# A change to a kernel

A Trainium2 kernel in raw Bass. Each change is traced through the code before it is run; then its result is given, and at the end why.

## The inputs

From the reference program:

~~~python
kernel_name = 'mk_seq_preln_d1_jaxref_r8_426b5c'
~~~

The reference program's inputs, by name, type and shape:

~~~text
L0_attn_x: float32 [4, 1024, 128]
L0_attn_Wq: float32 [128, 768]
L0_attn_Wk: float32 [128, 768]
L0_attn_Wv: float32 [128, 192]
L0_attn_Wb: float32 [128, 6]
L0_attn_Wa: float32 [128, 6]
L0_attn_A_log: float32 [6]
L0_attn_dt_bias: float32 [6]
L0_attn_conv_q: float32 [768, 4]
L0_attn_conv_k: float32 [768, 4]
L0_attn_conv_v: float32 [192, 4]
L0_attn_Wg: float32 [128, 192]
L0_attn_norm_w: float32 [32]
L0_attn_Wo: float32 [192, 128]
L0_ffn_Wqkv: float32 [6, 128, 3072]
L0_ffn_q_scale: float32 [6, 64]
L0_ffn_k_scale: float32 [6, 64]
L0_ffn_Wo: float32 [6, 1024, 128]
L0_ffn_ln_g: float32 [6, 128]
L0_ffn_ln_b: float32 [6, 128]
L0_ffn_W1: float32 [6, 128, 682]
L0_ffn_b1: float32 [6, 682]
L0_ffn_W2: float32 [6, 341, 128]
L0_ffn_b2: float32 [6, 128]
~~~

## The kernel

This version passes the check below. Parts that the changes do not touch are left out, as marked.

~~~python
from contextlib import ExitStack
import numpy as np
import concourse.bass as bass
from concourse import mybir
ALU = mybir.AluOpType
ACT = mybir.ActivationFunctionType
AX = mybir.AxisListType
F32 = mybir.dt.float32
BF16 = mybir.dt.bfloat16
P = 128
NB = 4
L = 1024
NT = L // P
C = NB * P
EPS = 1e-5
H1, DV, KS = 6, 32, 4
VD = H1 * DV
NQK = 2 * H1
NCH = NQK + 2
# ... lines 20 to 26 stand in the diff
FF = 341
FC = 3
FROWS = [P, P, FF - 2 * P]
# ... lines 30 to 33 left out
LN_EXP = "natural_log_exp_and_others"
# ... lines 35 to 43 left out
HU, UP = HEADS // 2, NP2 // 2
UNITS = 2 * NT * DEPTH
# ... lines 46 to 48 left out
ROTS = 8
NIT = UNITS * UP
LEAD = 6
FIRST, LAST = -LEAD, NIT + 8
VDMA = 16 * 2 * 2 * NW
M_ID, M_LE, M_GT, M_MEAN, M_ONES, M_HEADS, M_OFF = 0, 1, 2, 3, 4, 5, 6
NM = M_OFF + 2 * LEVELS
def linker(eng, sem):
    count = [0]
    def link(ins):
        count[0] += 1
        ins.then_inc(sem, 1)
        eng.wait_ge(sem, count[0])
# ... lines 62 to 64 left out
def along(ap, m):
    return ap.unsqueeze(2).to_broadcast([ap.shape[0], ap.shape[1], m])
def blocks(ap, n=NB):
    return ap.rearrange("p (b n) -> p b n", b=n)
def build(nc, x, w1, conv, wo1, rows1, masks, key_mask, rot, weights, out, x1_dram):
    with ExitStack() as whole:
        def names(*words):
            return [whole.enter_context(nc.semaphore(w)) for w in words]
        def sbuf(ctx, name, shape, dt=F32):
            return ctx.enter_context(nc.sbuf_tensor(name, shape, dt))
# ... lines 75 to 79 left out
        ident = msk[:, M_ID, :]
        ones = msk[:, M_ONES, :]
        C_EPS, C_L2, C_QSC, C_ZERO, C_NORM, C_NSC = range(6)
        def c(i):
            return cst[:, i:i + 1]
# ... lines 85 to 91 left out
def delta_layer(nc, sbuf, names, p, y, msk, ident, ones, cst, c, cols, load_done, init_done,
                x, w1, conv, wo1, rows1, masks, x1_dram):
    C_EPS, C_L2, C_QSC, C_ZERO, C_NORM, C_NSC = cols
    le, gt, mean_m = msk[:, M_LE, :], msk[:, M_GT, :], msk[:, M_MEAN, :]
    with ExitStack() as ctx:
        def sb(name, shape, dt=F32):
            return sbuf(ctx, name, shape, dt)
        w = sb("w1s", [P, NQK * P + VD + GW])
        cw = sb("cw", [P, NCH, KS])
        wo = sb("wo1s", [P, 2, P])
        rows = sb("rows", [P, 2 * H1 + DV])
# ... lines 103 to 118 stand in the diff
        t24 = sb("t24", [P, 12, NB, H1])
        ex = sb("ex", [P, 3, NB, H1])
# ... lines 121 to 125 left out
        tmp = sb("tmp", [P, 2, NB, P])
        kt = sb("kt", [P, 2, NB, P])
        tt = sb("tt", [P, 2, NB, P])
        tr = sb("tr", [P, 2, NB, P])
        p1 = sb("p1", [P, 2, NB, P])
        pm = sb("pm", [P, 4, NB, P])
# ... lines 132 to 146 stand in the diff
         sq_ready, ss_ready, rn_ready, qk_ready, front_ready, tail_kept, tap_ready, ln_done,
         conv_step) = names(
            "x_loaded", "x_turned", "xt_ready", "mean_ready", "xc_ready", "lnsq_ready", "var_ready",
# ... lines 150 to 163 left out
        with nc.Block() as block:
            @block.sync
            def _(sp):
                for dst, src in ((w[:], w1), (cw[:], conv), (wo[:], wo1), (msk[:], masks),
                                 (rows[:], rows1.partition_broadcast(P))):
                    sp.dma_start(dst, src).then_inc(load_done, 16)
                sp.wait_ge(load_done, 5 * 16)
            @block.vector
            def _(v):
                for i, value in ((C_EPS, EPS), (C_L2, 1e-12), (C_QSC, -0.5 * float(np.log(P))),
                                 (C_ZERO, 0.0), (C_NORM, 1e-24 * 2.0 ** LN_SHIFT),
# ... lines 175 to 182 stand in the diff
                v.tensor_scalar(neg_a[:], neg_a[:], -1.0, None, ALU.mult).then_inc(init_done, 1)
                v.wait_ge(init_done, 3)
            @block.scalar
            def _(a):
                a.wait_ge(load_done, 5 * 16)
                a.wait_ge(init_done, 1)
                a.activation(neg_a[:], rows[:, 0:H1], ACT.Exp).then_inc(init_done, 1)
                a.wait_ge(init_done, 3)
# ... lines 191 to 197 stand in the diff
                    if ahead:
                        sp.dma_start(xin[:], x[:, (t + 1) * P:(t + 2) * P, :].rearrange("b p d -> p b d"))\
                            .then_inc(x_loaded, 16)
# ... lines 201 to 228 stand in the diff
                        pe.matmul(p[6], wo[:, 0, :], ot[:, 0, :], start=True, stop=False)
                        pe.matmul(p[6], wo[0:VD - P, 1, :], ot[0:VD - P, 1, :], start=False, stop=True)\
# ... lines 231 to 270 stand in the diff
                        last = pe.transpose(at_b[:, P:VD], act_qkv[0:VD - P, NQK + 1, b * P:(b + 1) * P],
                                            ident[0:VD - P, 0:VD - P])
                    last.then_inc(v_turned, 1)
                    def norms(chunks):
                        for n in chunks:
                            pe.wait_ge(sq_ready, n + 1)
                            if n >= 2:
                                pe.wait_ge(ln_done, n - 1)
# ... lines 279 to 303 left out
                    def turn_k(h):
                        pe.wait_ge(at_ready, h + 1)
                        for b in range(NB):
# ... lines 307 to 313 stand in the diff
                    g = t24[:, 0, :, :].rearrange("p b h -> p (b h)")
                    for i, m in enumerate((le, gt, ones)):
# ... lines 316 to 321 left out
                    pe.wait_ge(qk_ready, NQK)
                    products(0)
                    decay(1)
                    products(1)
                    for h in range(2):
# ... lines 327 to 332 stand in the diff
                            n = [pair * 2 * (LEVELS - 1) + 2 * (i - 1) + x + 1 for x in range(2)]
                            for x in range(2):
# ... lines 335 to 341 left out
                                last.then_inc(p1_ready, 1)
                            if pair + 1 < H1 // 2 and 1 <= i <= 4:
# ... lines 344 to 356 stand in the diff
                                    pe.wait_ge(u_taken, 2 * pair - 1 + x)
# ... lines 358 to 364 stand in the diff
                                                     tt[:, x, b, :], start=True, stop=True)
                                last.then_inc(delta_ready, 1)
# ... lines 367 to 375 left out
                            for x in range(2):
                                turn_a(2 * pair + 2 + x)
# ... lines 378 to 383 stand in the diff
                            last.then_inc(u_ready, 1)
                        for x, h in enumerate(heads):
                            pe.wait_ge(u_taken, h + 1)
                            pe.wait_ge(kt_ready, h + 1)
# ... lines 388 to 397 left out
                @block.scalar
                def _(a):
# ... lines 400 to 415 stand in the diff
                        a.activation(om[:, 2, :], om[:, 1, :], ACT.Exp, scale=-0.5).then_inc(ostd_ready, 1)
                    def take_o():
# ... lines 418 to 429 stand in the diff
                            square(LAST_LN)
# ... lines 431 to 475 stand in the diff
                    def decays(h):
                        a.wait_ge(decay_ready, h + 1)
# ... lines 478 to 480 left out
                        a.activation(gam[:, h % 2, :, :], blocks(p[7]), ACT.Exp).then_inc(decay_exp, 1)
                    def take_at(h):
                        a.wait_ge(a_turned, h + 1)
                        if h >= 2:
                            a.wait_ge(ao_ready, (h // 2) * 2 * (LEVELS - 1))
                        a.activation(at[:, h % 2, :, :], blocks(p[6 + h % 2]), ACT.Copy).then_inc(at_ready, 1)
                    def take_kt(h):
                        a.wait_ge(ktok_ready, h + 1)
                        a.activation(kt[:, h % 2, :, :], blocks(p[6 + h % 2]), ACT.Copy).then_inc(kt_ready, 1)
                    a.wait_ge(v_turned, 1)
                    for i in range(2):
# ... lines 492 to 497 stand in the diff
                            if n >= 2:
                                a.wait_ge(rn_ready, n - 1)
                            a.activation(lg[:, n % 2, :], p[n % 2], ACT.Ln, bias=c(C_L2)).then_inc(ln_done, 1)
                        if n >= 1:
                            m = n - 1
                            a.wait_ge(ln_done, m + 1)
                            if m >= 2:
                                a.wait_ge(qk_ready, m - 1)
                            a.activation(rs[:, m % 2, :], lg[:, m % 2, :], ACT.Exp, scale=-0.5,
                                         bias=c(C_QSC) if m < H1 else c(C_ZERO)).then_inc(rn_ready, 1)
# ... lines 508 to 517 left out
                    for pair in range(H1 // 2):
                        more = pair + 1 < H1 // 2
                        for i in range(1, LEVELS):
                            for x in range(2):
                                n = pair * 2 * (LEVELS - 1) + 2 * (i - 1) + x + 1
                                a.wait_ge(p1_ready, n)
# ... lines 524 to 536 stand in the diff
                            for x in range(2):
# ... lines 538 to 546 stand in the diff
                            g.wait_ge(conv_ready, n - PRE + 1)
                        g.tensor_copy(src[:, :, 0:KS - 1], tail[0:m, n, :, :]).then_inc(front_ready, 1)
# ... lines 549 to 555 stand in the diff
                            g.wait_ge(ss_ready, n - 1)
                        g.tensor_tensor(sq[:, n % 2, :], act_qkv[:, n, :], act_qkv[:, n, :], ALU.mult)\
                            .then_inc(sq_ready, 1)
                    for pair in range(H1 // 2):
                        for i in range(1, LEVELS):
                            for x in range(2):
# ... lines 562 to 565 left out
                                    g.wait_ge(p1_ready, n - 4)
# ... lines 567 to 572 stand in the diff
                    link = linker(v, dve_step)
# ... lines 574 to 640 stand in the diff
                        src = p[4 + i][:, 0:2 * GW].rearrange("p (b n) -> p b n", b=2)
                        link(v.tensor_copy(ba[:, 2 * i:2 * i + 2, :], src[:, :, VD:GW]))
# ... lines 643 to 646 left out
                    for dst, src in ((NB_ABS, beta), (ND_ABS, dec)):
                        link(v.tensor_scalar(T, src, -1.0, None, ALU.mult))
# ... lines 649 to 654 stand in the diff
                    link(v.tensor_tensor(BETA, S1, E_BM, ALU.mult))
                    link(v.tensor_scalar(T, E_D, 2.0, None, ALU.add))
# ... lines 657 to 667 left out
                    def masked_decay(h):
                        if h >= 2:
                            v.wait_ge(decay_ready, h - 1)
                        for b in range(NB):
                            ins = v.tensor_scalar(gm[:, h % 2, b, :], gt, t24[:, 0, b, h:h + 1], None, ALU.mult)
# ... lines 673 to 680 stand in the diff
                             qk_ready, n + 1)
                    def weigh(h):
# ... lines 683 to 691 left out
                        for b in range(NB):
                            ins = v.scalar_tensor_tensor(am[:, x, b, :], p[6][:, b * P:(b + 1) * P],
                                                         t24[:, 1, b, h:h + 1], gam[:, x, b, :],
                                                         ALU.mult, ALU.mult)
                        ins.then_inc(a_ready, 1)
                        v.tensor_tensor(pm[:, h % 4, :, :], pm[:, h % 4, :, :], blocks(p[7]), ALU.mult)\
                            .then_inc(pm_ready, 1)
                    def first_t(h):
# ... lines 700 to 703 left out
                        if h >= 2:
                            v.wait_ge(p1_ready, h // 2 * 2 * (LEVELS - 1) - 1 + x)
# ... lines 706 to 720 left out
                    for pair in range(H1 // 2):
                        heads = (2 * pair, 2 * pair + 1)
                        more = pair + 1 < H1 // 2
# ... lines 724 to 726 left out
                        for i in range(1, LEVELS):
# ... lines 728 to 730 left out
                            for x, h in enumerate(heads):
                                n = pair * 2 * (LEVELS - 1) + 2 * (i - 1) + x + 1
# ... lines 733 to 739 stand in the diff
                                else:
                                    v.tensor_tensor(tt[:, x, :, :], tt[:, x, :, :], blocks(p[3 * x + 2]),
# ... lines 742 to 753 stand in the diff
                            link(v.tensor_tensor(r1[:, x, 0, :, :], ks, along(ex[:, 0, :, h], DV), ALU.mult))
                            v.tensor_tensor(o2[:, x, :, :], qs, along(ex[:, 0, :, h], DV), ALU.mult)
                            link(v.tensor_tensor(r1[:, x, 1, :, :], vt[:, :, h * DV:(h + 1) * DV],
                                                 r1[:, x, 0, :, :], ALU.subtract))
                            v.tensor_tensor(r1[:, x, 2, :, :], r1[:, x, 1, :, :], along(t24[:, 1, :, h], DV),
                                            ALU.mult).then_inc(r_ready, 1)
                        for x, h in enumerate(heads):
# ... lines 761 to 763 left out
                            v.tensor_tensor(u[:, x, 1, :, :], ups, along(ex[:, 1, :, h], DV),
                                            ALU.mult).then_inc(u_taken, 1)
# ... lines 766 to 768 left out
                        for x, h in enumerate(heads):
# ... lines 770 to 774 left out
                            v.tensor_tensor(state[:, h, :, :], state[:, h, :, :],
                                            blocks(p[3 * x + 2][:, P:2 * P]), ALU.add).then_inc(s_ready, 1)
                            v.wait_ge(s_ready, h + 1)
            nc.all_engine_barrier(sems_to_clear=range(first, x1_stored.num + 1))
# ... lines 779 to 789 left out
def local_layers(nc, sbuf, names, p, banks, y, msk, ident, c, cols, key_mask, rot, weights):
    C_EPS, C_ZERO, C_NORM, C_NSC = cols
    mean_m = msk[:, M_MEAN, :]
# ... lines 793 to 796 left out
    with ExitStack() as ctx:
        def sb(name, shape, dt=F32):
            return sbuf(ctx, name, shape, dt)
# ... lines 800 to 813 left out
        rs = sb("rs2", [P, 2, NB, HU])
# ... lines 815 to 817 left out
        ot = sb("ot2", [P, 3, C])
# ... lines 819 to 822 left out
        xc = sb("xc2", [P, C])
# ... lines 824 to 866 left out
        with nc.Block() as block:
# ... lines 868 to 874 left out
            def _(v):
# ... lines 876 to 878 left out
                v.tensor_copy(idb[:], ident).then_inc(init_ready, 1)
                v.wait_ge(w_init, 48)
                v.tensor_copy(kmask[:].rearrange("p t n -> p (t n)"), sq[:, 0, :]).then_inc(init_ready, 1)
                v.tensor_tensor(tabs[:].rearrange("p t i d -> p t (i d)"),
                                tabs[:].rearrange("p t i d -> p t (i d)"),
                                over_batches(w[:, W_S:W_S + 4 * DH], NT), ALU.mult).then_inc(init_ready, 1)
# ... lines 885 to 888 left out
        def all_layers():
            with nc.Block(no_gpsimd_drain=True) as block:
                @block.sync
                def _(sp):
                    for U in range(UNITS):
# ... lines 894 to 900 left out
                        for i in range(2):
# ... lines 902 to 905 left out
                            for x in range(2):
                                src = v_tok[:, slot, :, x * UP:(x + 1) * UP, :].rearrange("p b h d -> p b (h d)")
# ... lines 908 to 952 left out
                    def project(g, n):
                        U, i = item(g, n)
                        t, h, kind, b = U // 2, U % 2, i // 4, i % 4
                        use = a_use["x", g, n]
                        if i == 0:
                            pe.wait_ge(xs_ready, 2 * t + 2)
                            if U >= LU and U % LU < 2:
                                pe.wait_ge(wq_loaded, 32 * (U // LU - 1) + 16 * (U % LU + 1))
                        bank_free(use)
                        at = (W_K, W_Q, W_V)[kind] + h * 512
                        pe.matmul(a_bank(use), xs[:, t % 2, b * P:(b + 1) * P], w[:, at:at + 512],
                                  start=True, stop=True).then_inc(a_done, 1)
# ... lines 965 to 1026 left out
                    def output(g):
                        j = g % NP2
                        pe.wait_ge(t_taken, t_use["att", g] + 1)
                        layer, i = g // (NP2 * NT), g % (NP2 * NT)
                        if layer and i in (0, 4):
                            pe.wait_ge(wo_loaded, 32 * (layer - 1) + 16 * (i // 4 + 1))
                        if j == 0 and g:
                            pe.wait_ge(res_done, g // 8)
                        pe.matmul(out_bank, w[:, W_O + j * P:W_O + (j + 1) * P], ot[:, g % 3, :],
                                  start=(j == 0), stop=(j == NP2 - 1)).then_inc(o_done, 1)
# ... lines 1037 to 1089 left out
                    def square(g, n):
                        U, i = item(g, n)
                        use = a_use["x", g, n]
                        a.wait_ge(a_done, use + 1)
                        if i < 8:
                            r = U * 8 + i
                            if r >= 2:
                                a.wait_ge(red_done, r - 1)
                            a.activation(sq[:, r % 2, :], a_bank(use), ACT.Square).then_inc(sq_done, 1)
                        else:
                            b = i - 8
                            W = U - 2 if b < 2 else U - 1
                            if W >= 0:
                                a.wait_ge(vd[W % 2], VDMA * (W // 2 + 1))
                            a.activation(v_tok[:, (2 * U + b // 2) % 3, b % 2, :, 0:DH],
                                         a_bank(use).rearrange("p (h d) -> p h d", h=HU), ACT.Copy)\
                                .then_inc(a_free[use % 2], 1)
# ... lines 1107 to 1369 left out
        x1 = sbuf(ctx, "x1f", [P, NB, P])
# ... lines 1371 to 1419 left out
    base = ((half + np.float32(0.4 * DH)) / np.float32(1.4 * DH)).astype(np.float64)
    scale = base[None, :] ** ((pos - L // 2) / (WIN // 2))[:, None].astype(np.float64)
# ... lines 1422 to 1436 left out
    conv = rows(np.concatenate([a["conv_q"], a["conv_k"], a["conv_v"]]), NCH).reshape(P, NCH, KS)
# ... lines 1438 to 1458 left out
    x1_dram = nc.dram_tensor("x1_dram", (P, NB, L), F32, kind="Internal").ap()
# ... lines 1460 to 1469 left out
~~~

## The check

Each version is built for the chip and then run in the instruction-level simulator with its race detector on. The run must end, and the outputs must be finite and agree with the reference within bounds. A version can fail by a data race, a semaphore race, a deadlock, NaN or inf, wrong values, a read of memory that it has not written, or a refusal by the build. The simulator fills memory that was never written with NaN and refuses most reads of bytes that still belong to an earlier tile.

## Change 1, to the kernel above

~~~diff
--- before.py
+++ after.py
@@ -20,7 +20,7 @@
 GW = VD + 2 * H1
 LEVELS = 7
 ATANH_TERMS = 9
-PRE = 4
+PRE = 2
 DEPTH, HEADS, DH, WIN = 6, 16, 64, 32
 INNER = HEADS * DH
 NP2 = HEADS // 2
@@ -103,16 +103,15 @@
         neg_a = sb("neg_a", [P, H1])
         pre = sb("pre", [P, PRE, NB, KS - 1 + P])
         tail = sb("tail", [P, NCH, NB, KS - 1])
-        act_qkv = sb("act_qkv", [P, NCH, C])
+        acts = sb("acts", [P, 2, NCH, C])
         state = sb("state", [P, H1, NB, DV])
         xin = sb("xin", [P, NB, P])
-        xt = sb("xt", [P, 2, C])
+        xt = sb("xt", [P, 3, C])
         xc = sb("xc", [P, C])
         xn = sb("xn", [P, C])
         sq = sb("sq", [P, 2, C])
         lg = sb("lg", [P, 2, C])
         rs = sb("rs", [P, 2, C])
-        cv = sb("cv", [P, PRE, C])
         vt = sb("vt", [P, NB, VD])
         sg = sb("sg", [P, 2, NB, VD])
         ba = sb("ba", [P, NB, 2 * H1])
@@ -132,15 +131,13 @@
         ao = sb("ao", [P, 4, NB, P])
         r1 = sb("r1", [P, 2, 3, NB, DV])
         u = sb("u", [P, 2, 2, NB, DV])
-        o = sb("o", [P, NB, VD])
+        os = sb("os", [P, 2, NB, VD])
         o2 = sb("o2", [P, 2, NB, DV])
         ot = sb("ot", [P, 2, C])
-        osq = sb("osq", [P, NB, VD])
+        osq = tmp[:].rearrange("p x b n -> p (x b n)")[:, 0:NB * VD].rearrange("p (b n) -> p b n", b=NB)
         om = sb("om", [P, 4, NB * H1])
-        x1 = sb("x1", [P, C])
-        lsq = sb("lsq", [P, C])
-        llg = sb("llg", [P, C])
-        lrs = sb("lrs", [P, C])
+        x1 = xin[:].rearrange("p b n -> p (b n)")
+        lsq, llg, lrs = ot[:, 0, :], lg[:, 1, :], rs[:, 1, :]
         dve_step, act_step, pool_step = names("dve_step", "act_step", "pool_step")
         (x_loaded, x_turned, xt_ready, mean_ready, xc_ready, lnsq_ready, var_ready, rstd_ready,
          xn_ready, proj_ready, pre_ready, conv_ready, silu_ready, gates_ready, gates_taken,
@@ -175,8 +172,7 @@
                                  (C_NSC, 0.5 * LN_SHIFT * float(np.log(2.0)))):
                     v.memset(c(i), value)
                 v.memset(tail[:], 0.0)
-                v.memset(act_qkv[:], 0.0)
-                v.memset(cv[:], 0.0)
+                v.memset(acts[:], 0.0)
                 v.memset(state[:], 0.0).then_inc(init_done, 1)
                 v.wait_ge(init_done, 1)
                 v.wait_ge(init_done, 2)
@@ -191,7 +187,11 @@
         first = dve_step.num
         for t in range(-1, NT + 1):
             attend, behind, ahead = 0 <= t < NT, t >= 1, t + 1 < NT
-            LAST_LN, NEXT_LN = 1, 1 + behind
+            NEXT_LN, LAST_LN = 1, 1 + ahead
+            act_qkv, conv = acts[:, t % 2, :, :], acts[:, (t + 1) % 2, :, :]
+            o, o_old = os[:, t % 2, :, :], os[:, (t - 1) % 2, :, :]
+            xt_new, xt_old = xt[:, (t + 1) % 3, :], xt[:, (t - 1) % 3, :]
+            CONV_BANKS = (1, 4)
             with nc.Block(no_gpsimd_drain=True) as block:
                 @block.sync
                 def _(sp):
@@ -201,28 +201,28 @@
                         sp.wait_ge(x_loaded, 16)
                     if behind:
                         sp.wait_ge(x1_ready, 1)
-                        sp.dma_start(x1_dram[:, :, (t - 1) * P:t * P], blocks(x1[:])).then_inc(x1_stored, 16)
+                        sp.dma_start(x1_dram[:, :, (t - 1) * P:t * P], blocks(x1)).then_inc(x1_stored, 16)
                         sp.wait_ge(x1_stored, 16)
                 @block.tensor
                 def _(pe):
                     def turn_x():
                         pe.wait_ge(x_loaded, 16)
+                        for b in range(NB):
+                            last = pe.transpose(p[2][:, b * P:(b + 1) * P], xin[:, b, :], ident)
+                        last.then_inc(x_turned, 1)
+                    def mean_x():
+                        pe.wait_ge(xt_ready, 1)
+                        pe.matmul(p[3], mean_m, xt_new, start=True, stop=True).then_inc(mean_ready, 1)
+                    def variance(n, bank):
+                        pe.wait_ge(lnsq_ready, n)
+                        pe.matmul(bank, mean_m, lsq, start=True, stop=True).then_inc(var_ready, 1)
+                    def turn_o():
+                        pe.wait_ge(on_ready, 1)
                         if attend:
                             pe.wait_ge(kt_ready, H1)
                         for b in range(NB):
-                            last = pe.transpose(p[6][:, b * P:(b + 1) * P], xin[:, b, :], ident)
-                        last.then_inc(x_turned, 1)
-                    def mean_x():
-                        pe.wait_ge(xt_ready, 1)
-                        pe.matmul(p[7], mean_m, xt[:, (t + 1) % 2, :], start=True, stop=True).then_inc(mean_ready, 1)
-                    def variance(n, bank):
-                        pe.wait_ge(lnsq_ready, n)
-                        pe.matmul(bank, mean_m, lsq[:], start=True, stop=True).then_inc(var_ready, 1)
-                    def turn_o():
-                        pe.wait_ge(on_ready, 1)
-                        for b in range(NB):
-                            pe.transpose(p[6][:, b * P:(b + 1) * P], o[:, b, 0:P], ident)
-                            last = pe.transpose(p[7][0:VD - P, b * P:(b + 1) * P], o[:, b, P:VD], ident)
+                            pe.transpose(p[6][:, b * P:(b + 1) * P], o_old[:, b, 0:P], ident)
+                            last = pe.transpose(p[7][0:VD - P, b * P:(b + 1) * P], o_old[:, b, P:VD], ident)
                         last.then_inc(on_turned, 1)
                     def output():
                         pe.wait_ge(ot_ready, 2)
@@ -231,40 +231,38 @@
                             .then_inc(wo_ready, 1)
                     def mean_1():
                         pe.wait_ge(x1_ready, 1)
-                        pe.matmul(p[7], mean_m, x1[:], start=True, stop=True).then_inc(mean_ready, 1)
+                        pe.matmul(p[7], mean_m, x1, start=True, stop=True).then_inc(mean_ready, 1)
+                    def project(n):
+                        m = P if n < NCH - 1 else VD - P
+                        if n == 0:
+                            pe.wait_ge(xn_ready, 1)
+                        if n >= 2:
+                            pe.wait_ge(tap_ready, n - 1)
+                        pe.matmul(p[CONV_BANKS[n % 2]][0:m, :], w[:, n * P:n * P + m], xn[:], start=True, stop=True)\
+                            .then_inc(proj_ready, 1)
                     if not attend:
                         if ahead:
                             turn_x()
                             mean_x()
-                            variance(NEXT_LN, p[6])
+                            variance(NEXT_LN, p[2])
+                            for n in range(NCH):
+                                project(n)
                         if behind:
                             turn_o()
                             output()
                             mean_1()
                             variance(LAST_LN, p[7])
                         return
-                    for n in range(NCH):
-                        m = P if n < NCH - 1 else VD - P
-                        if behind and n == 4:
-                            turn_o()
-                        if behind and n == 6:
-                            output()
-                        if behind and n == 8:
-                            mean_1()
-                        if n >= 4:
-                            pe.wait_ge(tap_ready, n - 3)
-                        pe.matmul(p[n % 4][0:m, :], w[:, n * P:n * P + m], xn[:], start=True, stop=True)\
-                            .then_inc(proj_ready, 1)
-                    if behind:
-                        variance(LAST_LN, p[7])
                     for b in range(NB):
                         last = pe.matmul(p[4 + b // 2][:, (b % 2) * GW:(b % 2 + 1) * GW],
                                          xn[:, b * P:(b + 1) * P], w[:, NQK * P + VD:NQK * P + VD + GW],
                                          start=True, stop=True)
                     last.then_inc(gates_ready, 1)
+                    if ahead:
+                        turn_x()
+                        mean_x()
+                        variance(NEXT_LN, p[2])
                     pe.wait_ge(silu_ready, NCH)
-                    if behind:
-                        pe.wait_ge(rstd_ready, LAST_LN)
                     for b in range(NB):
                         at_b = p[6 + b // 2][:, (b % 2) * VD:(b % 2 + 1) * VD]
                         pe.transpose(at_b[:, 0:P], act_qkv[:, NQK, b * P:(b + 1) * P], ident)
@@ -307,7 +305,6 @@
                             last = pe.transpose(p[6 + h % 2][:, b * P:(b + 1) * P],
                                                 act_qkv[:, H1 + h, b * P:(b + 1) * P], ident)
                         last.then_inc(ktok_ready, 1)
-                    pe.wait_ge(tap_ready, NCH)
                     norms(range(H1))
                     pe.wait_ge(g_ready, 1)
                     pe.wait_ge(gates_taken, 2)
@@ -327,6 +324,9 @@
                         turn_a(h)
                     for h in range(2):
                         turn_k(h)
+                    if ahead:
+                        pe.wait_ge(xn_ready, 1)
+                    pe.wait_ge(ln_done, NQK)
                     for pair in range(H1 // 2):
                         heads = (2 * pair, 2 * pair + 1)
                         for i in range(1, LEVELS):
@@ -344,13 +344,20 @@
                                 if i == 1:
                                     pe.wait_ge(kt_ready, 2 * pair + 2)
                                 (decay, products)[(i - 1) % 2](2 * pair + 2 + (i - 1) // 2)
-                            elif ahead and pair + 1 == H1 // 2:
+                            chunk = pair * (LEVELS - 1) + i - 1
+                            if ahead and chunk < NCH:
+                                if i <= 2 and pair:
+                                    pe.wait_ge(u_taken, 2 * pair)
+                                project(chunk)
+                            if behind and pair + 1 == H1 // 2:
                                 if i == 1:
-                                    turn_x()
+                                    turn_o()
                                 elif i == 2:
-                                    mean_x()
-                                elif i == 4:
-                                    variance(NEXT_LN, p[6])
+                                    output()
+                                elif i == 3:
+                                    mean_1()
+                                elif i == 5:
+                                    variance(LAST_LN, p[7])
                             for x in range(2):
                                 pe.wait_ge(p1_taken, n[x])
                                 if i == 1 and pair:
@@ -358,7 +365,7 @@
                                     pe.wait_ge(s_ready, 2 * pair - 1 + x)
                                 if i < LEVELS - 1:
                                     for b in range(NB):
-                                        pe.matmul(p[3 * x + 1][:, b * P:(b + 1) * P], tt[:, x, b, :],
+                                        pe.matmul(p[3 * x][:, b * P:(b + 1) * P], tt[:, x, b, :],
                                                   p1[:, x, b, :], start=True, stop=True)
                                 for b in range(NB):
                                     last = pe.matmul(p[3 * x + 2][:, b * P:(b + 1) * P], p1[:, x, b, :],
@@ -378,6 +385,8 @@
                         for x, h in enumerate(heads):
                             pe.wait_ge(tri_ready, h + 1)
                             pe.wait_ge(r_ready, h + 1)
+                            if ahead:
+                                pe.wait_ge(tap_ready, min(NCH, (pair + 1) * (LEVELS - 1)))
                             for b in range(NB):
                                 last = pe.matmul(p[3 * x + 1][:, b * DV:(b + 1) * DV], tt[:, x, b, :],
                                                  r1[:, x, 2, b, :], start=True, stop=True)
@@ -400,16 +409,14 @@
                     link = linker(a, act_step)
                     def square(n):
                         a.wait_ge(xc_ready, n)
-                        a.activation(lsq[:], xc[:], ACT.Square).then_inc(lnsq_ready, 1)
+                        a.activation(lsq, xc[:], ACT.Square).then_inc(lnsq_ready, 1)
                     def rstd(n, bank_of_var):
                         a.wait_ge(var_ready, n)
-                        link(a.activation(llg[:], bank_of_var, ACT.Ln, bias=c(C_EPS)))
-                        a.activation(lrs[:], llg[:], ACT.Exp, scale=-0.5).then_inc(rstd_ready, 1)
+                        link(a.activation(llg, bank_of_var, ACT.Ln, bias=c(C_EPS)))
+                        a.activation(lrs, llg, ACT.Exp, scale=-0.5).then_inc(rstd_ready, 1)
                     def take_x():
                         a.wait_ge(x_turned, 1)
-                        if behind:
-                            a.wait_ge(x1_ready, 1)
-                        a.activation(xt[:, (t + 1) % 2, :], p[6], ACT.Copy).then_inc(xt_ready, 1)
+                        a.activation(xt_new, p[2], ACT.Copy).then_inc(xt_ready, 1)
                     def inverse_o():
                         a.wait_ge(om_ready, 1)
                         link(a.activation(om[:, 1, :], om[:, 0, :], ACT.Ln, scale=1.0 / DV, bias=c(C_EPS)))
@@ -418,12 +425,27 @@
                         a.wait_ge(on_turned, 1)
                         a.activation(ot[:, 0, :], p[6], ACT.Copy).then_inc(ot_ready, 1)
                         a.activation(ot[0:VD - P, 1, :], p[7][0:VD - P, :], ACT.Copy).then_inc(ot_ready, 1)
-                    a.preload_act_table_set(LN_EXP)
+                    def take(n):
+                        m = P if n < NCH - 1 else VD - P
+                        a.wait_ge(proj_ready, n + 1)
+                        if n >= PRE:
+                            a.wait_ge(conv_ready, n - PRE + 1)
+                            a.wait_ge(tail_kept, n - PRE + 1)
+                        a.activation(pre[0:m, n % PRE, :, KS - 1:], blocks(p[CONV_BANKS[n % 2]][0:m, :]), ACT.Copy)\
+                            .then_inc(pre_ready, 1)
+                    def last_tap(n):
+                        m = P if n < NCH - 1 else VD - P
+                        a.activation(conv[0:m, n, :], p[CONV_BANKS[n % 2]][0:m, :], ACT.Copy,
+                                     scale=cw[0:m, n, KS - 1:KS]).then_inc(tap_ready, 1)
                     if not attend:
+                        a.preload_act_table_set(LN_EXP)
                         if ahead:
                             take_x()
                             square(NEXT_LN)
-                            rstd(NEXT_LN, p[6])
+                            rstd(NEXT_LN, p[2])
+                            for n in range(NCH):
+                                take(n)
+                                last_tap(n)
                         if behind:
                             inverse_o()
                             take_o()
@@ -431,45 +453,20 @@
                             rstd(LAST_LN, p[7])
                         a.wait_ge(rstd_ready, 1)
                         return
-                    if behind:
-                        inverse_o()
-                    def take(n):
-                        m = P if n < NCH - 1 else VD - P
-                        a.wait_ge(proj_ready, n + 1)
-                        if n >= PRE:
-                            a.wait_ge(conv_ready, n - PRE + 1)
-                            a.wait_ge(tail_kept, n - PRE + 1)
-                        a.activation(pre[0:m, n % PRE, :, KS - 1:], blocks(p[n % 4][0:m, :]), ACT.Copy)\
-                            .then_inc(pre_ready, 1)
-                    def last_tap(n):
-                        m = P if n < NCH - 1 else VD - P
-                        if n >= PRE:
-                            a.wait_ge(silu_ready, n - PRE + 1)
-                        a.activation(cv[0:m, n % PRE, :], p[n % 4][0:m, :], ACT.Copy,
-                                     scale=cw[0:m, n, KS - 1:KS]).then_inc(tap_ready, 1)
-                    def silu(n):
-                        a.wait_ge(conv_ready, n + 1)
-                        a.activation(act_qkv[:, n, :], cv[:, n % PRE, :], ACT.Silu).then_inc(silu_ready, 1)
-                    for n in range(NCH + PRE):
-                        if behind and n == 4:
-                            take_o()
-                        if behind and n == 10:
-                            square(LAST_LN)
-                        if n < NCH:
-                            take(n)
-                        if n >= PRE:
-                            silu(n - PRE)
-                        if n < NCH:
-                            last_tap(n)
                     a.wait_ge(gates_ready, 1)
                     for i in range(2):
                         src = p[4 + i][:, 0:2 * GW].rearrange("p (b n) -> p b n", b=2)
                         a.activation(sg[:, t % 2, 2 * i:2 * i + 2, :], src[:, :, 0:VD], ACT.Silu)\
                             .then_inc(gates_taken, 1)
-                    a.wait_ge(silu_ready, NCH)
+                    for n in range(NCH):
+                        a.activation(act_qkv[:, n, :], act_qkv[:, n, :], ACT.Silu).then_inc(silu_ready, 1)
+                        if ahead and n == 3:
+                            take_x()
+                        if ahead and n == 9:
+                            square(NEXT_LN)
                     a.preload_act_table_set(LN_EXP)
-                    if behind:
-                        rstd(LAST_LN, p[7])
+                    if ahead:
+                        rstd(NEXT_LN, p[2])
                     a.wait_ge(e1_asked, 1)
                     for i in (3, 4, 5):
                         a.activation(t24[:, i + 3, :, :], t24[:, i, :, :], ACT.Exp).then_inc(e1_ready, 1)
@@ -492,6 +489,8 @@
                         a.activation(vt[:, 2 * i:2 * i + 2, :],
                                      p[6 + i][:, 0:2 * VD].rearrange("p (b n) -> p b n", b=2), ACT.Copy)\
                             .then_inc(v_ready, 1)
+                    if ahead:
+                        a.wait_ge(xn_ready, 1)
                     for n in range(NQK + 1):
                         if n < NQK:
                             a.wait_ge(ss_ready, n + 1)
@@ -524,13 +523,19 @@
                                 a.activation(p1[:, x, :, :], blocks(p[3 * x]), ACT.Copy).then_inc(p1_taken, 1)
                             if more and i in (1, 3):
                                 decays(2 * pair + 2 + i // 2)
-                            if ahead and not more:
+                            chunk = pair * (LEVELS - 1) + i - 1
+                            if ahead and chunk < NCH:
+                                take(chunk)
+                                last_tap(chunk)
+                            if behind and pair == 1 and i == 1:
+                                inverse_o()
+                            if behind and not more:
                                 if i == 1:
-                                    take_x()
-                                elif i == 3:
-                                    square(NEXT_LN)
-                                elif i == 5:
-                                    rstd(NEXT_LN, p[6])
+                                    take_o()
+                                elif i == 4:
+                                    square(LAST_LN)
+                                elif i == 6:
+                                    rstd(LAST_LN, p[7])
                         if more:
                             for x in range(2):
                                 take_at(2 * pair + 2 + x)
@@ -538,9 +543,7 @@
                                 take_kt(2 * pair + 2 + x)
                 @block.gpsimd
                 def _(g):
-                    if not attend:
-                        return
-                    for n in range(NCH):
+                    def keep_tail(n):
                         m = P if n < NCH - 1 else VD - P
                         src = pre[0:m, n % PRE, :, :]
                         if n >= PRE:
@@ -549,7 +552,11 @@
                         g.wait_ge(front_ready, n + 1)
                         g.wait_ge(pre_ready, n + 1)
                         g.tensor_copy(tail[0:m, n, :, :], src[:, :, P:P + KS - 1]).then_inc(tail_kept, 1)
-                    g.wait_ge(tail_kept, NCH)
+                    if not attend:
+                        if ahead:
+                            for n in range(NCH):
+                                keep_tail(n)
+                        return
                     for n in range(NQK):
                         g.wait_ge(silu_ready, n + 1)
                         if n >= 2:
@@ -567,6 +574,9 @@
                                 g.tensor_tensor(ao[:, 2 * x + i % 2, :, :], at[:, x, :, :],
                                                 over_batches(msk[:, M_OFF + LEVELS + i, :]), ALU.mult)\
                                     .then_inc(ao_ready, 1)
+                            chunk = pair * (LEVELS - 1) + i - 2
+                            if ahead and 0 <= chunk < NCH:
+                                keep_tail(chunk)
                     g.wait_ge(ao_ready, H1 * (LEVELS - 1))
                 @block.vector
                 def _(v):
@@ -574,67 +584,58 @@
                     def done(ins, sem, n):
                         ins.then_inc(sem, 1)
                         v.wait_ge(sem, n)
-                    def centre(n, src):
+                    def centre(n, src, bank):
                         v.wait_ge(mean_ready, n)
-                        v.tensor_tensor(xc[:], src, p[7], ALU.subtract).then_inc(xc_ready, 1)
+                        v.tensor_tensor(xc[:], src, bank, ALU.subtract).then_inc(xc_ready, 1)
                     def normed(n, dst):
                         v.wait_ge(xc_ready, n)
                         v.wait_ge(rstd_ready, n)
-                        v.tensor_tensor(dst, blocks(xc[:]), blocks(lrs[:]), ALU.mult).then_inc(xn_ready, 1)
+                        v.tensor_tensor(dst, blocks(xc[:]), blocks(lrs), ALU.mult).then_inc(xn_ready, 1)
                     flat = "p b (h d) -> p (b h) d"
                     old = sg[:, (t - 1) % 2, :, :]
+                    o_flat = o_old.rearrange(flat, h=H1)
                     def squares_o():
-                        link(v.tensor_tensor(osq[:], o[:], o[:], ALU.mult))
-                        v.tensor_reduce(om[:, 0, :], osq[:].rearrange(flat, h=H1), AX.X, ALU.add).then_inc(om_ready, 1)
+                        link(v.tensor_tensor(osq, o_old, o_old, ALU.mult))
+                        v.tensor_reduce(om[:, 0, :], osq.rearrange(flat, h=H1), AX.X, ALU.add).then_inc(om_ready, 1)
                         link(v.tensor_tensor(old.rearrange(flat, h=H1), old.rearrange(flat, h=H1),
                                              over_batches(rows[:, 2 * H1:2 * H1 + DV], NB * H1), ALU.mult))
                     def gated_o():
                         v.wait_ge(ostd_ready, 1)
-                        link(v.tensor_tensor(o[:].rearrange(flat, h=H1), o[:].rearrange(flat, h=H1),
-                                             along(om[:, 2, :], DV), ALU.mult))
-                        v.tensor_tensor(o[:], o[:], old, ALU.mult).then_inc(on_ready, 1)
+                        link(v.tensor_tensor(o_flat, o_flat, along(om[:, 2, :], DV), ALU.mult))
+                        v.tensor_tensor(o_old, o_old, old, ALU.mult).then_inc(on_ready, 1)
                     def residual():
                         v.wait_ge(wo_ready, 1)
-                        done(v.tensor_tensor(x1[:], p[6], xt[:, (t - 1) % 2, :], ALU.add), x1_ready, 1)
+                        done(v.tensor_tensor(x1, p[6], xt_old, ALU.add), x1_ready, 1)
                     def last_block():
                         return y[:, :, (t - 1) * P + 1:t * P + 1]
+                    def convolve(n):
+                        m = P if n < NCH - 1 else VD - P
+                        v.wait_ge(pre_ready, n + 1)
+                        v.wait_ge(front_ready, n + 1)
+                        v.wait_ge(tap_ready, n + 1)
+                        dst = blocks(conv[0:m, n, :])
+                        for tap in range(KS - 1):
+                            if tap:
+                                v.wait_ge(conv_step, n * (KS - 2) + tap)
+                            v.scalar_tensor_tensor(dst, pre[0:m, n % PRE, :, tap:tap + P], cw[0:m, n, tap:tap + 1],
+                                                   dst, ALU.mult, ALU.add)\
+                                .then_inc(conv_step if tap < KS - 2 else conv_ready, 1)
                     if not attend:
                         if ahead:
                             v.wait_ge(xt_ready, 1)
-                            centre(NEXT_LN, xt[:, (t + 1) % 2, :])
+                            centre(NEXT_LN, xt_new, p[3])
                             normed(NEXT_LN, blocks(xn[:]))
+                            for n in range(NCH):
+                                convolve(n)
+                            v.wait_ge(conv_ready, NCH)
                         if behind:
                             squares_o()
                             gated_o()
                             residual()
-                            centre(LAST_LN, x1[:])
+                            centre(LAST_LN, x1, p[7])
                             normed(LAST_LN, last_block())
                         v.wait_ge(xn_ready, 1)
                         return
-                    if behind:
-                        squares_o()
-                    def tap_count(n, tap):
-                        return n // 2 * 2 * (KS - 2) + 2 * tap + n % 2 + 1
-                    for pair in range(0, NCH, 2):
-                        v.wait_ge(pre_ready, pair + 2)
-                        v.wait_ge(front_ready, pair + 2)
-                        v.wait_ge(tap_ready, pair + 2)
-                        for tap in range(KS - 1):
-                            for n in (pair, pair + 1):
-                                m = P if n < NCH - 1 else VD - P
-                                if tap:
-                                    v.wait_ge(conv_step, tap_count(n, tap - 1))
-                                dst = blocks(cv[0:m, n % PRE, :])
-                                ins = v.scalar_tensor_tensor(dst, pre[0:m, n % PRE, :, tap:tap + P],
-                                                             cw[0:m, n, tap:tap + 1], dst, ALU.mult, ALU.add)
-                                ins.then_inc(conv_step if tap < KS - 2 else conv_ready, 1)
-                        if behind and pair == 0:
-                            gated_o()
-                        if behind and pair == 4:
-                            residual()
-                        if behind and pair == 6:
-                            centre(LAST_LN, x1[:])
-                    v.wait_ge(conv_ready, NCH)
                     v.wait_ge(gates_ready, 1)
                     v.wait_ge(gates_taken, 2)
                     for i in range(2):
@@ -649,6 +650,12 @@
                         link(v.tensor_tensor(dst, T, src, ALU.min))
                     link(v.tensor_scalar(POS, dec, 0.0, None, ALU.max))
                     done(v.tensor_scalar(NB_MIN, beta, 0.0, None, ALU.min), e1_asked, 1)
+                    if ahead:
+                        v.wait_ge(xt_ready, 1)
+                        centre(NEXT_LN, xt_new, p[3])
+                        normed(NEXT_LN, blocks(xn[:]))
+                    if behind:
+                        squares_o()
                     v.wait_ge(e1_ready, 3)
                     link(v.tensor_scalar(T, E_B, 1.0, None, ALU.add))
                     link(v.reciprocal(S1, T))
@@ -673,8 +680,6 @@
                         ins.then_inc(gm_ready, 1)
                     for h in range(2):
                         masked_decay(h)
-                    if behind:
-                        normed(LAST_LN, last_block())
                     for n in range(NQK):
                         v.wait_ge(rn_ready, n + 1)
                         done(v.tensor_tensor(act_qkv[:, n, :], act_qkv[:, n, :], rs[:, n % 2, :], ALU.mult),
@@ -733,7 +738,7 @@
                                 v.wait_ge(delta_ready, n)
                                 v.wait_ge(t_ready, n)
                                 if i < LEVELS - 1:
-                                    v.tensor_tensor(tr[:, x, :, :], tr[:, x, :, :], blocks(p[3 * x + 1]),
+                                    v.tensor_tensor(tr[:, x, :, :], tr[:, x, :, :], blocks(p[3 * x]),
                                                     ALU.subtract)
                                     v.tensor_tensor(tt[:, x, :, :], tt[:, x, :, :], blocks(p[3 * x + 2]),
                                                     ALU.subtract).then_inc(t_ready, 1)
@@ -742,12 +747,18 @@
                                                     ALU.subtract).then_inc(tri_ready, 1)
                             if more and i in (2, 4):
                                 weigh(2 * pair + 1 + i // 2)
-                            if ahead and not more:
+                            chunk = pair * (LEVELS - 1) + i - 1
+                            if ahead and chunk < NCH:
+                                convolve(chunk)
+                            if behind and pair == 1 and i == 4:
+                                gated_o()
+                            if behind and not more:
                                 if i == 2:
-                                    v.wait_ge(xt_ready, 1)
-                                    centre(NEXT_LN, xt[:, (t + 1) % 2, :])
-                                elif i == LEVELS - 1:
-                                    normed(NEXT_LN, blocks(xn[:]))
+                                    residual()
+                                elif i == 3:
+                                    centre(LAST_LN, x1, p[7])
+                                elif i == 6:
+                                    normed(LAST_LN, last_block())
                         for x, h in enumerate(heads):
                             v.wait_ge(ks_ready, h + 1)
                             ks, qs = blocks(p[3 * x][:, 0:P]), blocks(p[3 * x][:, P:2 * P])
~~~

### Trace

1. Hunks in order.
 - PRE 4→2. `act_qkv`+`cv` become `acts` [P,2,NCH,C]; `xt` gets 3 slots; `o` becomes `os` with 2 slots; `osq` aliases `tmp`; `x1` aliases `xin`; `lsq, llg, lrs` alias `ot[:,0]`, `lg[:,1]`, `rs[:,1]`.
 - Per tile: LN numbering swaps; `act_qkv`/`conv` and `o`/`o_old` by parity, `xt_new`/`xt_old` over 3 slots; CONV_BANKS (1, 4).
 - Sync: the store reads aliased `x1`.
 - PE: x through banks 2/3; `project` moves into the pair loop for the next tile; behind work moves to the last pair; the tr product moves from bank 3x+1 to 3x; a `tap_ready` wait is added before u.
 - ACT: take/last_tap in the loop, silu in place. Pool: `keep_tail` in the loop. DVE: `convolve` in the loop.

2. Space. With C=512 fp32, a C row is 2048 B and NCH=14. Old: act_qkv 28672, cv 8192, pre 4·4·131·4=8384, xt 4096, o 3072, osq 3072, x1/lsq/llg/lrs 8192; sum 63680. New: acts 57344, pre 4192, xt 6144, os 6144; sum 73824. Growth is 10144 B. The total includes left-out tensors such as y, so it cannot be formed.

3. `xin`/`x1` alias. SP loads xin for t+1 at block start, waits 16, then waits x1_ready and stores. DVE `residual` writes x1 after wo_ready. PE `turn_x` reads xin and x_turned follows. Does residual follow turn_x? wo_ready comes from PE `output`, later in PE order than turn_x; ACT waited x_turned for xt_ready, and DVE waited xt_ready before `centre`. That orders the read before the write. The next block's load follows x1_stored. Within t=NT, no load exists.

4. `lsq`=ot[:,0]. square(NEXT_LN) writes it during silu; variance reads it; DVE waits rstd_ready. take_o later writes ot[:,0] on ACT after rstd, which waited var_ready. square(LAST_LN) on ACT waits xc_ready 2; centre follows x1_ready, from residual after wo_ready, so `output` has read ot. That closes. For t=NT, numbers: ahead false, LAST_LN=1; mean_ready, xc_ready and xn_ready each reach 1. For t=-1: NEXT_LN=1.

5. `llg`=lg[:,1], `lrs`=rs[:,1]. The early rstd(NEXT) writes lg1, rs1; DVE reads rs1 in normed; ACT waits `xn_ready` 1 before the n loop. Late rstd(LAST) writes them at the last pair, i=6. rs1's last qk reader is n=11 on DVE, qk_ready 12. PE waits qk_ready NQK before products; ACT passes p1_ready, which depends on that. lg1 is read by ACT with rn_ready later; DVE waited it. Closed.

6. Counts in block t with ahead and behind: mean_ready: mean_x 1, mean_1 2. centre(NEXT=1), centre(LAST=2). PE mean_x waits xt_ready 1. variance(1, p[2]), variance(2, p[7]). Consistent.

7. `osq`=tmp. squares_o runs on DVE after normed. tmp's other users stand in left-out lines (probably DVE masking). squares_o has squares linked, then the reduce incs om_ready without a DVE wait, reading osq; the next link waits the following instruction's own increment on dve_step. Does a later tmp write race with the reduce's read? On DVE, the instruction that this next link waits for stands behind the reduce, so a later write is ordered after the reduce's read. Other engines using tmp are unseen.

8. `inverse_o` at pair 1, i=1 on ACT waits om_ready; writes om 1, 2. gated_o pair 1, i=4 waits ostd_ready. turn_o at pair 2, i=1 waits on_ready 1 and kt_ready 6. ACT take_kt(4), take_kt(5) come at the end of pair 1, before pair 2. No cycle.

9. Banks at the silu/gates phase. turn_x writes p[2], mean_x p[3], variance p[2]. Norms use banks n%2 = 0, 1. Previous blocks end with a barrier from Block. p[2] next writer: variance after lnsq_ready, after take_x. `centre` reads p[3]; who writes p[3] next? Decay, products or p1 in left-out lines; PE waits `xn_ready` 1 before pairs when ahead, and p1 bank is 3x. norms(0) waits sq_ready, using p[0]. ACT rstd reads p[2] before. g_ready comes from DVE later than centre. Gates p[4], p[5] are read by DVE before e1_asked.

10. Conv banks 1 and 4 in the pair loop. Before this, does anything hold them? Norm bank 1: PE waits ln_done NQK. ln_done 12 covers n=11 reading p[1]. Bank 4, 5: gates, read before. First project(0) → p[1] after p1 products. The delta for tr is now bank 3x, where p1's product also lands: PE waits p1_taken n[x] (ACT read finished) before writing p[3x]. Next step p1 product into p[3x] must wait DVE's tr read: its wait lies in left-out lines "335 to 341", presumably t_ready. t_ready is increased by the tt update after tr, DVE in order; before the change, the p1 product needed tr new, thus t_ready of that step. The t_ready inc is attached to the tt instruction, while the tr read precedes it in the DVE FIFO. That product also reads tr, so the needed wait is the same.

11. Project(n) for n=2: waits tap_ready n-1=1, so last_tap(0) has read p[1]; take(0) precedes it on ACT. u products at end of pair 0 write p[3x+1] = p[1], p[4]: tap_ready wait min(14, 6)=6, chunks 0..5 read. For pair 1: chunk 6, i=1: `if i <= 2 and pair: wait u_taken 2*pair`=2; so DVE has read u from p[1] and p[4]. The state product goes to p[3x+2][:,P:2P]. The o output sits in unseen lines, possibly p[3x+1] columns beyond NB*DV.

12. What of o's read after u_taken? Old code: delta tr writes p[3x+1] at pair 1, i=1 with waits `u_taken 2*pair - 1 + x` and `s_ready`. u products use [:, b*DV] columns 0..127. The o product likely lands in u's bank 3x+1 or 3x+2, [0:P], with state in [P:2P]. Old waits cover both by s_ready. The state update reads p[3x+2][:,P:2P], so p[3x+2][:,0:P] is naturally the o product. ks/qs take p[3x][0:2P]. Then u in p[3x+1], as u_taken alone fits. Bank 3x has a new tr writer; its ks readers precede r_ready.

13. project(6) at i=1 pair 1 runs in PE before `pe.wait_ge(p1_taken)`. u_taken 2 comes from DVE end of pair 0, reachable. Pair 2: chunks 12, 13 at i=1, 2; u_taken 4. Good. At i=1 DVE convolve(12) is after the t update, needing delta_ready from PE after project(12); fine. tap_ready wait on ACT needs p1_ready, earlier. take(n) waits conv_ready n-1 (PRE=2) and tail_kept n-1.

14. Deadlock over Pool lag. keep_tail(chunk) with chunk = pair·6+i-2, for i 1..6: pair 0 gives -1..4, pair 1 5..10, pair 2 11..16 → 11, 12, 13. All 14 are covered. take(n) on ACT needs tail_kept n-1, i.e. chunk n-2 kept, at Pool iteration i-1 of the same pair indexing. Pool's ao for iteration i waits `p1_ready n-4` in unseen form: p1_ready two iterations back, plus at_ready. Chunk n-2 sits after ao of iteration k=n-1 (k counting chunk slots), needing p1_ready through iteration n-3. Met. keep_tail waits conv_ready n-PRE+1 before front copy: chunk n-2 needs conv_ready n-3. DVE convolve(n-1) needs front_ready n, Pool slot n (one later). Pool slot n requires ao of slot n first, which needs p1_ready n-2 only, but at a pair boundary also at_ready for the next pair. Take n-1=5, the last slot of pair 0: keep_tail(5) is at pair 1, i=1 on Pool, after ao(pair 1, i=1), which waits at_ready 3 (take_at(2)). DVE convolve(5) in pair 0, i=6 blocks on front_ready 6. take_at(2) on ACT needs a_turned 3: PE turn_a(2), in the pair-end area `for x in range(2): turn_a(2*pair+2+x)`.

15. Can PE reach turn_a(2) with DVE blocked at convolve(5)? at diffs: turn_a after the i loop, before the u products. It waits a_ready, from weigh(2), weigh(3) at DVE i=2, 4 — earlier than convolve(5). The i=6 iteration on PE needs p1_taken, among others, and nothing of convolve(5); the DVE tri update precedes convolve(5). ACT: slot 5 take(5) needs conv_ready 4, tail_kept 4 (chunk 3, Pool slot 4), last_tap(5), then take_at(2). take_at bank p[6] is free by pm_ready. ao at i=1 of pair 1 then runs, front copy of chunk 5 follows: waits conv_ready 4. No cycle. take_at(2) waits ao_ready (h//2)·12=12, all of pair 0's Pool ao: Pool slot 5 ao, then at pair 0 i=6 keep_tail(4) needing conv_ready 3. Met. Pair 1 to 2 is chunk 11, alike: at_ready 5 is reachable.

16. Pool ao(pair 1, i=1) writes ao slots 2x+1; its PE readers in pair 0 use p1_ready 13-4 and 14-4, independent of DVE's convolve(5). Final: chunk 13 at pair 2, i=2 on DVE; Pool slot i=3. Pool i=3 ao waits p1_ready of i=1. PE at i=2 then needs nothing of Pool i=3. Then DVE goes on to residual at i=2 after convolve(13). Fine.

17. Tail: PE at pair 2: turn_o at i=1 writes p[6], p[7]; previously turn_x wrote p[6] there. kt_ready waits cover them; the DVE pm read of p[7] precedes via weigh(5). variance(LAST,p[7]) at i=5 waits lnsq_ready 2, from ACT i=4, needing xc_ready 2 from DVE i=3; DVE i=3 needs mean_ready 2 from PE i=3, needing x1_ready at DVE i=2, needing wo_ready at PE i=2, needing ot_ready 2 at ACT i=1. DVE i=2 needs delta_ready i=2, from PE after output; PE i=3 begins with products needing t_ready of i=2, before residual in DVE. No cycle. DVE i=6 normed needs rstd at ACT i=6, after p1_ready i=6? For i=6 ACT's p1 wait holds; PE i=6 does it. The `xn_ready` end count is 2.

18. xn: project at slots reads xn, written by normed earlier; gates of the same tile read xn before `normed(NEXT)`: DVE waited gates_ready. Good. The `conv` half is written with ACT Copy at n, first write each tile. Row 64.. of chunk 13: VD-P=64 partitions only; silu over all reads memset zeros. `conv` name shadows the function argument `conv`, assigned inside `delta_layer`: `conv` was a parameter, used in SP's initial block closure `(cw[:], conv)`. That Block body runs at decoration, before the loop reassigns. Fine.

19. DVE same-engine order: convolve waits conv_step n·2+tap: 2 taps each, n=0: 1, 2. Last tap waits conv_step 2n+2. Good. Silu in the next block follows the barrier. The next tile's `tail_kept`, `silu_ready` counts start fresh by clears at the block end; t=-1 conv_step ends at 28, cleared likewise. At loop end DVE does not wait conv_ready 14 when attending, but ACT take(n) waits only 12, Pool's keep_tail(13) waits 12. Whether the last conv_ready increment is ordered with the clear: later DVE links and the engine drain at Block end stand behind it. tail_kept 14: Pool's last is followed by the ao_ready wait; Block(no_gpsimd_drain=True) does not drain Pool. The old code had `g.wait_ge(tail_kept, NCH)` to settle this. Who now waits tail_kept 14 in an attending block? ACT take(13) waits 12; nobody waits 13, 14. In the t=-1 block too, Pool returns with no wait. front_ready 14 is awaited by DVE, but tail_kept 13, 14 by none.

20. Is this copy ordered with the barrier and clear? keep_tail(13) waits front_ready 14 then issues the copy with inc tail_kept; Pool then reaches the Block end with no drain. The semaphore clear of tail_kept (range(first, …)) by `all_engine_barrier(sems_to_clear=...)` is not ordered with that increment unless a drain occurs. In the t=-1 block nothing follows on Pool. Also the next block's ACT take(1) writes pre slot 1, and Pool reads pre: pre slot 1 for chunk 13. In an attending block the later ao_ready wait names increments of later Pool instructions (i=4..6 of pair 2 follow keep_tail(13) at i=3), so with in-order completion tail_kept 14 lies behind ao_ready 36; in t=-1 no such line exists. The Trainium skill says consecutive Pool instructions do not act as a barrier between Q7 cores, and asks for a wait on the producer's completion semaphore between them where one reads partitions that a different core wrote.

21. Forecast: deadlock, aliases and banks close. The open place is Pool's last `tail_kept` increment in the t=-1 block, with `g.wait_ge(tail_kept, NCH)` removed and the Pool drain off, against the clear. An increment unordered with a clear is a semaphore race. Whether the barrier itself drains Pool is unseen. The old trailing waits (`ao_ready` on Pool, `rstd_ready`, `xn_ready`) suggest that it does not, so the semaphore race is met first.

Verdict before the run: it fails with a semaphore race (chance of passing: 36 in 100).

### Result

The version passed the check. It also gave the right result on a Trainium2 chip.

## Why change 1 passed

A near version was refused by the build:

~~~text
AssertionError: ran out of SBUF while allocating tensor ot (dt.float32[128, 2, 512]); need 4096B, have 2400B (base=226944, top=229344)
  line 86, in build: delta_layer(nc, sbuf, names, p, y, msk, ident, ones, cst, c,
  line 136, in delta_layer: ot = sb("ot", [P, 2, C])
  line 98, in sb: return sbuf(ctx, name, shape, dt)
  line 74, in sbuf: return ctx.enter_context(nc.sbuf_tensor(name, shape, dt))
~~~

From that version to this one (the hunks that bear on the fault; 4 others are left out):

~~~diff
--- before.py
+++ after.py
@@ -21,5 +21,5 @@
 LEVELS = 7
 ATANH_TERMS = 9
-PRE = 4
+PRE = 2
 DEPTH, HEADS, DH, WIN = 6, 16, 64, 32
 INNER = HEADS * DH
@@ -135,10 +135,8 @@
         o2 = sb("o2", [P, 2, NB, DV])
         ot = sb("ot", [P, 2, C])
-        osq = sb("osq", [P, NB, VD])
+        osq = tmp[:].rearrange("p x b n -> p (x b n)")[:, 0:NB * VD].rearrange("p (b n) -> p b n", b=NB)
         om = sb("om", [P, 4, NB * H1])
-        x1 = sb("x1", [P, C])
-        lsq = sb("lsq", [P, C])
-        llg = sb("llg", [P, C])
-        lrs = sb("lrs", [P, C])
+        x1 = xin[:].rearrange("p b n -> p (b n)")
+        lsq, llg, lrs = ot[:, 0, :], lg[:, 1, :], rs[:, 1, :]
         dve_step, act_step, pool_step = names("dve_step", "act_step", "pool_step")
         (x_loaded, x_turned, xt_ready, mean_ready, xc_ready, lnsq_ready, var_ready, rstd_ready,
@@ -204,5 +202,5 @@
                     if behind:
                         sp.wait_ge(x1_ready, 1)
-                        sp.dma_start(x1_dram[:, :, (t - 1) * P:t * P], blocks(x1[:])).then_inc(x1_stored, 16)
+                        sp.dma_start(x1_dram[:, :, (t - 1) * P:t * P], blocks(x1)).then_inc(x1_stored, 16)
                         sp.wait_ge(x1_stored, 16)
                 @block.tensor
@@ -412,9 +410,9 @@
                     def square(n):
                         a.wait_ge(xc_ready, n)
-                        a.activation(lsq[:], xc[:], ACT.Square).then_inc(lnsq_ready, 1)
+                        a.activation(lsq, xc[:], ACT.Square).then_inc(lnsq_ready, 1)
                     def rstd(n, bank_of_var):
                         a.wait_ge(var_ready, n)
-                        link(a.activation(llg[:], bank_of_var, ACT.Ln, bias=c(C_EPS)))
-                        a.activation(lrs[:], llg[:], ACT.Exp, scale=-0.5).then_inc(rstd_ready, 1)
+                        link(a.activation(llg, bank_of_var, ACT.Ln, bias=c(C_EPS)))
+                        a.activation(lrs, llg, ACT.Exp, scale=-0.5).then_inc(rstd_ready, 1)
                     def take_x():
                         a.wait_ge(x_turned, 1)
@@ -492,4 +490,6 @@
                                      p[6 + i][:, 0:2 * VD].rearrange("p (b n) -> p b n", b=2), ACT.Copy)\
                             .then_inc(v_ready, 1)
+                    if ahead:
+                        a.wait_ge(xn_ready, 1)
                     for n in range(NQK + 1):
                         if n < NQK:
@@ -591,11 +591,11 @@
                         v.wait_ge(xc_ready, n)
                         v.wait_ge(rstd_ready, n)
-                        v.tensor_tensor(dst, blocks(xc[:]), blocks(lrs[:]), ALU.mult).then_inc(xn_ready, 1)
+                        v.tensor_tensor(dst, blocks(xc[:]), blocks(lrs), ALU.mult).then_inc(xn_ready, 1)
                     flat = "p b (h d) -> p (b h) d"
                     old = sg[:, (t - 1) % 2, :, :]
                     o_flat = o_old.rearrange(flat, h=H1)
                     def squares_o():
-                        link(v.tensor_tensor(osq[:], o_old, o_old, ALU.mult))
-                        v.tensor_reduce(om[:, 0, :], osq[:].rearrange(flat, h=H1), AX.X, ALU.add).then_inc(om_ready, 1)
+                        link(v.tensor_tensor(osq, o_old, o_old, ALU.mult))
+                        v.tensor_reduce(om[:, 0, :], osq.rearrange(flat, h=H1), AX.X, ALU.add).then_inc(om_ready, 1)
                         link(v.tensor_tensor(old.rearrange(flat, h=H1), old.rearrange(flat, h=H1),
                                              over_batches(rows[:, 2 * H1:2 * H1 + DV], NB * H1), ALU.mult))
@@ -606,5 +606,5 @@
                     def residual():
                         v.wait_ge(wo_ready, 1)
-                        done(v.tensor_tensor(x1[:], p[6], xt_old, ALU.add), x1_ready, 1)
+                        done(v.tensor_tensor(x1, p[6], xt_old, ALU.add), x1_ready, 1)
                     def last_block():
                         return y[:, :, (t - 1) * P + 1:t * P + 1]
~~~

The space cut makes buffers share bytes. The tightest place is `lsq, llg, lrs = ot[:, 0, :], lg[:, 1, :], rs[:, 1, :]`. DVE's `normed(NEXT_LN, ...)` reads `rs[:, 1, :]`, while ACT's norm loop soon writes that slot. `a.wait_ge(xn_ready, 1)` before the loop holds ACT until that read is done. For `x1` on `xin`, `residual` follows `wo_ready`, which PE raises after `turn_x`. The next load follows `sp.wait_ge(x1_stored, 16)` and the block barrier. `take_o` writes `ot[:, 0, :]` after `rstd(NEXT_LN, ...)` has waited for the variance matmul. `square(LAST_LN)` writes it only after `output` has read it.

The deciding limit comes from the message: at `ot`, 4096 B were needed and 2400 B were left. PRE 4→2 shrinks `pre` from 8384 to 4192 B, so 6592 B stand free at `ot` and 2496 B after it. A separate `osq` of 3072 B would still not fit, nor would the four 2048 B buffers. The aliases remove 3072 + 8192 = 11264 B, and 15456 B go in all. PRE=2 alone, without the aliases, was not run.

The trace in hindsight. Steps 19 to 21 went wrong. They found, correctly, that no wait reaches `tail_kept` 13 and 14 in the t=-1 block. The removed `g.wait_ge(tail_kept, NCH)` never ran in that block, since the old Pool code returned at once under `if not attend:`, so its removal took no guard away there. They then took `nc.Block(no_gpsimd_drain=True)` to mean that the clear is unordered with Pool's last increment. The flag stands on the Block. The clear stands in a separate call, `nc.all_engine_barrier(sems_to_clear=range(first, x1_stored.num + 1))`, which names all engines. The trailing `ao_ready`, `rstd_ready` and `xn_ready` waits were read as a sign that this barrier does not settle Pool, and they do not show that. The passed check shows no semaphore race there. How the barrier settles Pool is not printed, so that mechanism is likely only.

Step 7 left the `tmp` alias half open. `squares_o` writes and reads it on DVE: its first `link` waits for the squares before the reduce, and, as the Trainium skill gives VectorE a strict FIFO queue, its second `link`, behind the reduce, covers the reduce's read too. Step 2's growth of 10144 B recounts correctly. Steps 3, 4 and 5 closed the `xin`, `ot` and `rs` aliases on the lines that hold them.

To carry over. When scratch buffers are folded into live ones to fit SBUF, check for each alias the wait between the borrower's last read and the owner's next write. Do not forecast a race on a semaphore clear from a Block flag when a separate all-engine barrier performs the clear.
